# A change to a kernel

A Trainium2 kernel in raw Bass. Each change is traced through the code before it is run; then its result is given, and at the end why.

## The inputs

From the reference program:

~~~python
kernel_name = 'mk_seq_preln_d4_jaxref_r8_b746d8'
~~~

The reference program's inputs, by name, type and shape:

~~~text
L0_attn_x: float32 [8, 512, 128]
L0_attn_ln_gamma: float32 [128]
L0_attn_ln_beta: float32 [128]
L0_attn_w_qkv: float32 [128, 384]
L0_attn_b_qkv: float32 [384]
L0_attn_w_out: float32 [128, 128]
L0_attn_b_out: float32 [128]
L0_ffn_Wg: float32 [16, 128]
L0_ffn_bias_corr: float32 [16]
L0_ffn_W1: float32 [16, 64, 128]
L0_ffn_W2: float32 [16, 128, 64]
L0_ffn_Ws1: float32 [128, 128]
L0_ffn_Ws2: float32 [128, 128]
L1_attn_Wq: float32 [128, 128]
L1_attn_bq: float32 [128]
L1_attn_Wk: float32 [128, 128]
L1_attn_bk: float32 [128]
L1_attn_Wv: float32 [128, 128]
L1_attn_bv: float32 [128]
L1_attn_Wp: float32 [128, 128]
L1_attn_bp: float32 [128]
L1_ffn_Wqkv: float32 [384, 128]
L1_ffn_bqkv: float32 [384]
L1_ffn_Wo: float32 [128, 128]
L1_ffn_bo: float32 [128]
L1_ffn_g1: float32 [128]
L1_ffn_be1: float32 [128]
L1_ffn_g2: float32 [128]
L1_ffn_be2: float32 [128]
L1_ffn_Wg: float32 [8, 128]
L1_ffn_W1: float32 [8, 128, 512]
L1_ffn_b1: float32 [8, 512]
L1_ffn_W2: float32 [8, 512, 128]
L1_ffn_b2: float32 [8, 128]
L2_attn_W_in: float32 [128, 512]
L2_attn_conv_w: float32 [256, 4]
L2_attn_conv_b: float32 [256]
L2_attn_W_x: float32 [256, 33]
L2_attn_w_dt: float32 [256]
L2_attn_b_dt: float32 [256]
L2_attn_A_log: float32 [256, 16]
L2_attn_D: float32 [256]
L2_attn_W_out: float32 [256, 128]
L2_ffn_gate_w: float32 [8, 128]
L2_ffn_expert_bias: float32 [8]
L2_ffn_w_up: float32 [8, 512, 128]
L2_ffn_w_down: float32 [8, 128, 512]
L3_attn_Wq: float32 [128, 128]
L3_attn_bq: float32 [128]
L3_attn_Wk: float32 [128, 128]
L3_attn_bk: float32 [128]
L3_attn_Wv: float32 [128, 128]
L3_attn_bv: float32 [128]
L3_attn_Wo: float32 [128, 128]
L3_ffn_Wr: float32 [8, 128]
L3_ffn_A: float32 [8, 64, 128]
L3_ffn_Bw: float32 [8, 128, 64]
~~~

## The kernel

This version passes the check below. Parts that the changes do not touch are left out, as marked.

~~~python
from contextlib import ExitStack
import concourse.bass as bass
import numpy as np
from concourse import mybir
F32 = mybir.dt.float32
BF16, I32 = mybir.dt.bfloat16, mybir.dt.int32
ALU = mybir.AluOpType
ACT = mybir.ActivationFunctionType
AX = mybir.AxisListType
P = 128
B, T, C = 8, 512, 128
NT = T // P
# ... lines 13 to 34 left out
SB, SH, SD = 8, 4, 32
DI, DS, DC = 256, 16, 4
NCH = DI // P
# ... lines 38 to 41 left out
ROW = C + 1
# ... lines 43 to 49 left out
PACK_C = [("win", 512), ("convw", 8), ("convb", 2), ("convr", 1024), ("wxd", 256), ("wxp", 192),
# ... lines 51 to 62 left out
        self.tensor, self.at, o = tensor, {}, 0
# ... lines 64 to 118 left out
def build(nc, x, pa, pb, pc, pd, pk, pkb, w1e, w2e, wa3, wb3, unused, out):
    top = ExitStack()
    with top:
# ... lines 122 to 126 left out
        banks = top.enter_context(nc.psum_tensor("banks", [P, 2, 4, 512], F32))
# ... lines 128 to 139 left out
        def buffers(ctx, tag, whole=True, words=ROOM):
            names = {"y": [P, NT, C], "h": [P, NT, C], "base": [P, NT, C], "hT": [P, T],
# ... lines 142 to 237 left out
        def norm_gpsimd(st, gp, t=0.0):
# ... lines 239 to 251 left out
        def attention_all(tag, xres, w, scale, causal=False, corners=False, swapped=None, double=None, bo=None,
                          load=None, store=None, mixed=None, gated=None):
            wq, wk, wv, wo, bq, bk, bv = w
            with ExitStack() as ctx:
# ... lines 256 to 263 left out
                hT, hT2, oT, onorm = room("hT", [P, T]), room("hT2", [P, T]), room("oT", [P, T]), room("onorm", [P, NT, C])
# ... lines 265 to 267 left out
                if gated:
                    wr, wup, wdown, out_view = gated
# ... lines 270 to 280 left out
                def S(name):
                    if name not in used:
                        used[name] = pool[len(used)]
                    return used[name]
# ... lines 285 to 289 left out
                def begin(b):
                    return 64.0 * b - lead_in
# ... lines 292 to 307 left out
                if gated:
# ... lines 309 to 345 left out
                def vector_maxima(dve):
                    for g in range(NGB):
                        for c in range(8):
# ... lines 349 to 352 left out
                            dve.tensor_reduce(both[:, :, c], m_bank(u)[:, :, 0:keys[c % NT]], AX.X,
# ... lines 354 to 372 left out
                def vector_first(dve):
# ... lines 374 to 388 left out
                    for n, (name, swap) in enumerate((("q", "qs"), ("k", "ks"))):
                        yield s_mark((swap if swapped else name, 0)) + 0.2
                        own, rest = q32[:, n, :], r32[:, n, :]
# ... lines 392 to 404 left out
                        link(dve, dve.tensor_tensor(rest, own, parts[:, 0, n], ALU.subtract))
                        link(dve, dve.tensor_copy(parts[:, 1, n], rest))
                        i = dve.tensor_tensor(parts[:, 2, n], rest, parts[:, 1, n], ALU.subtract)
# ... lines 408 to 441 left out
                def vector_gated(dve):
                    link = links["vector"]
                    for b in range(B):
# ... lines 445 to 461 left out
                        link(dve, dve.tensor_reduce(m1, logits, AX.X, ALU.max))
                        link(dve, dve.tensor_tensor(eq, logits, m1.broadcast_to([P, E8]), ALU.is_equal))
                        link(dve, dve.tensor_tensor(v, eq, kc("ramp8"), ALU.mult))
                        link(dve, dve.tensor_reduce(place[:, 0:1], v, AX.X, ALU.max))
                        link(dve, dve.tensor_tensor(eq, v, place[:, 0:1].broadcast_to([P, E8]), ALU.is_equal))
                        link(dve, dve.scalar_tensor_tensor(second, eq, -3e38, logits, ALU.mult, ALU.add))
                        link(dve, dve.tensor_reduce(m2, second, AX.X, ALU.max))
# ... lines 469 to 473 left out
                        link(dve, dve.tensor_reduce(place[:, 1:2], v, AX.X, ALU.max))
# ... lines 475 to 505 left out
                def scalar_gated(act):
                    for b in range(B):
# ... lines 508 to 512 left out
                        for j in range(NT):
                            i = act.activation(ly[:, j, :], xres[:, b, j, :], ACT.Identity, bias=lsmall[:, 3, j:j + 1],
# ... lines 515 to 753 left out
                def scalar_places(act):
                    for u in places:
# ... lines 756 to 760 left out
                        if n:
                            act.activation(Ks[:, 0, pair, :], s_bank(u), ACT.Identity, bias=last_one[:, 0:1]).then_inc(S("s_read"), 1)
# ... lines 763 to 771 left out
                def scalar_batch(act, b):
# ... lines 773 to 776 left out
                    if double:
                        act.activation(hT[:, :], s_bank(("turn", b)), ACT.Identity, bias=double[1],
                                       scale=double[0]).then_inc(S("s_read"), 1)
                    else:
                        act.activation(hT[:, :], s_bank(("turn", b)), ACT.Copy).then_inc(S("s_read"), 1)
# ... lines 782 to 784 left out
                    for name in names:
                        to, n, bias = targets[name]
# ... lines 787 to 792 left out
                        if b == 0 and not swapped:
                            act.activation(parts[:, 0, n, :], s_bank((name, b)), ACT.Identity, bias=bias)
                        act.activation(to[:, n, :], s_bank((name, b)), ACT.Identity, bias=bias).then_inc(S("s_read"), 1)
# ... lines 796 to 800 left out
                def sync_set(sp):
                    yield begin(0) - 1.0
                    if load is not None:
                        x_in, tables, tables_in, rest, rest_in = load
# ... lines 805 to 808 left out
                        for a in range(0, rest.shape[1], 2048):
                            n = min(rest.shape[1], a + 2048)
                            sp.dma_start(rest[:, a:n], rest_in[:, a:n]).then_inc(S("rest_loaded"), 16)
                        yield begin(B) + 20.0
                        sp.wait_ge(S("rest_loaded"), 16 * -(-rest.shape[1] // 2048))
# ... lines 814 to 966 left out
                def tensor_batch(pe, b):
# ... lines 968 to 974 left out
                    for name in names:
# ... lines 976 to 978 left out
                        pe.matmul(s_bank((name, b)), weights[name], hT[:, :], start=True, stop=True).then_inc(S("s_written"), 1)
                    yield m_at["v", b]
                    m_free(pe, ("v", b))
                    for j in range(NT):
                        i = pe.matmul(m_bank(("v", b))[:, 0, j * P:(j + 1) * P], hT[:, j * P:(j + 1) * P], wv, start=True, stop=True)
# ... lines 984 to 1005 left out
                if gated:
# ... lines 1007 to 1015 left out
        def rank(st, dve, big, vals, n, ranks, t=NT):
# ... lines 1017 to 1024 left out
            link(dve, dve.tensor_reduce(ranks, gt, AX.X, ALU.add))
# ... lines 1026 to 1060 left out
        def moe0(st, wa, tag):
            buf, link = st.buf, st.chain["vector"]
            bank = banks[:, st.index]
            x_sb, y_sb, hT = buf["x"], buf["y"], buf["hT"]
# ... lines 1065 to 1072 left out
            def vector(dve):
# ... lines 1074 to 1077 left out
                dve.tensor_copy(hT[:, :], bank[:, 0, :]).then_inc(S("hT_ready"), 1)
# ... lines 1079 to 1115 left out
                link(dve, dve.tensor_reduce(tot, wsel, AX.X, ALU.add))
# ... lines 1117 to 1154 left out
            def tensor(pe):
# ... lines 1156 to 1160 left out
                for j in range(NT):
                    i = pe.matmul(bank[:, 3, j * E0:(j + 1) * E0], hT[:, j * P:(j + 1) * P], wa("wg0"),
                                  start=True, stop=True)
                i.then_inc(S("logits"), 1)
                for c in range(9):
# ... lines 1166 to 1169 left out
                    pe.matmul(bank[:, 1 + c % 2, :], w, hT[:, :], start=True, stop=True).then_inc(S("hidden"), 1)
# ... lines 1171 to 1219 left out
        def experts(st, S, t0, share, func, w_up, w_down, weight, acc, hbuf, logits_read):
            bank, hT = banks[:, st.index], st.buf["hT"]
# ... lines 1222 to 1226 left out
            def tensor(pe):
                def up(n):
                    if n >= 2:
                        pe.wait_ge(S("acted"), n - 1)
                    pe.matmul(bank[:, n % 2, :], w_up[:, n * P:(n + 1) * P], hT[:, :],
# ... lines 1232 to 1280 left out
        def units_all(x_view, hold_view, wb, run):
            with ExitStack() as ctx:
# ... lines 1283 to 1286 left out
                hT, oT, h2T, qkT = room("hT", [P, 2, T]), room("oT", [P, 2, T]), room("h2T", [P, 2, T]), room("qkT", [P, 2, 2, T])
# ... lines 1288 to 1297 left out
                def S(name):
                    if name not in used:
                        used[name] = pool[len(used)]
                    return used[name]
# ... lines 1302 to 1307 left out
                def begin(n):
                    return UNIT * n
# ... lines 1310 to 1367 left out
                def vector_core(dve, n):
                    t, r = begin(n), n % 2
                    for head in range(SH):
# ... lines 1371 to 1374 left out
                        link(dve, dve.tensor_reduce(mx[:, r, head], Sc[:, head, :].rearrange("p (j k) -> p j k", j=NT), AX.X, ALU.max))
# ... lines 1376 to 1410 left out
                def vector_route(dve, n):
# ... lines 1412 to 1417 left out
                    link(dve, dve.tensor_reduce(best[:, :], logits, AX.X, ALU.max))
# ... lines 1419 to 1421 left out
                    link(dve, dve.tensor_reduce(first[:, :], eq[:, :, :], AX.X, ALU.max))
# ... lines 1423 to 1432 left out
                    link(dve, dve.tensor_reduce(slot[:, :], pos[:, :, :], AX.X, ALU.add))
# ... lines 1434 to 1462 left out
                def scalar_unit(act, n):
# ... lines 1464 to 1468 left out
                    read(act.activation(hT[:, r, :], M_of("y", n), ACT.Copy), "y", n)
                    for i, name in enumerate(("q", "k")):
# ... lines 1471 to 1474 left out
                        read(act.activation(qkT[:, r, i, :], M_of(name, n), ACT.Identity, bias=wb("cols")[:, i:i + 1]), name, n)
# ... lines 1476 to 1480 left out
                def scalar_exps(act, n):
                    t, r = begin(n), n % 2
                    for head in range(SH):
# ... lines 1484 to 1487 left out
                        for j in range(NT):
                            i = act.activation(prob[:, r, head, j * P:(j + 1) * P], Sc[:, head, j * P:(j + 1) * P], ACT.Exp,
                                               bias=neg[:, r, head, j:j + 1], scale=float(SD) ** -0.5)
# ... lines 1491 to 1499 left out
                def tensor_unit(pe, n):
# ... lines 1501 to 1505 left out
                    for name, weight in (("q", "wq"), ("k", "wk")):
# ... lines 1507 to 1509 left out
                        written(pe.matmul(M_of(name, n), wb(weight), hT[:, r, :], start=True, stop=True), name, n)
                    yield t + MARKS["v"]
                    wait_free(pe, "v", n)
                    for j in range(NT):
                        i = pe.matmul(M_of("v", n)[:, j * P:(j + 1) * P], hT[:, r, j * P:(j + 1) * P], wb("wv"),
# ... lines 1515 to 1596 left out
        def blocks_all(tag, blocks, func, w_rows, run, bias):
            columns = 2 * FF + (NF + C if bias else 0)
            with ExitStack() as ctx:
                def room(name, shape, dt=F32):
                    return sb(ctx, tag + name, shape, dt)
                RING = 8
# ... lines 1603 to 1610 left out
                def S(name):
                    if name not in used:
                        used[name] = pool[len(used)]
                    return used[name]
# ... lines 1615 to 1619 left out
                def vector_starts(dve):
# ... lines 1621 to 1628 left out
                    link(dve, dve.tensor_reduce(nb, over, AX.X, ALU.add))
                    pairs = table[:, 0:E8 * E8].rearrange("p (e k) -> p e k", e=E8)
                    link(dve, dve.tensor_tensor(pairs, nb.unsqueeze(1).broadcast_to([P, E8, E8]), tri(E8), ALU.mult))
                    link(dve, dve.tensor_reduce(cbx, pairs, AX.X, ALU.add))
# ... lines 1633 to 1638 left out
                    link(dve, dve.tensor_reduce(ex, past, AX.X, ALU.add))
# ... lines 1640 to 1642 left out
                    link(dve, dve.tensor_reduce(gone, past, AX.X, ALU.add))
# ... lines 1644 to 1688 left out
                def tensor_ups(pe):
                    for j in range(blocks):
                        yield at(j) + 2.6
                        pe.wait_ge(S("yT"), j + 1)
                        if j >= 3:
                            pe.wait_ge(S("acted"), NF * (j - 2) if bias else j - 2)
# ... lines 1695 to 1698 left out
                def tensor_downs(pe):
                    for j in range(blocks):
                        yield at(j) + 7.0
                        pe.wait_ge(S("acted"), NF * (j + 1) if bias else j + 1)
                        if j >= 2:
                            pe.wait_ge(S("evicted"), j - 1)
                        for f in range(NF):
                            i = pe.matmul(D[:, j % 2, 0:C], hb[:, j % 3, f * P:(f + 1) * P],
                                          wbuf[:, j % RING, FF + f * C:FF + (f + 1) * C], start=f == 0, stop=f == NF - 1)
                        i.then_inc(S("down"), 1)
                def scalar_blocks(act):
                    for j in range(blocks):
                        yield at(j) + 3.9
                        act.wait_ge(S("up"), j + 1)
                        if j >= 3:
                            act.wait_ge(S("down"), j - 2)
                        if not bias:
                            act.activation(hb[:, j % 3, :], U[:, j % 3, :], func).then_inc(S("acted"), 1)
                            continue
                        for f in range(NF):
                            act.activation(hb[:, j % 3, f * P:(f + 1) * P], U[:, j % 3, f * P:(f + 1) * P], func,
                                           bias=wbuf[:, j % RING, 2 * FF + f:2 * FF + f + 1]).then_inc(S("acted"), 1)
                def vector_turns(dve):
                    for j in range(blocks):
                        yield at(j) + 1.0
                        dve.wait_ge(S("turned"), j + 1)
                        if j >= 3:
                            dve.wait_ge(S("up"), j - 2)
                        dve.tensor_copy(yT[:, j % 3, :], Tn[:, j % 2, 0:P]).then_inc(S("yT"), 1)
                def vector_out(dve):
                    for j in range(blocks):
                        yield at(j) + 8.5
                        dve.wait_ge(S("down"), j + 1)
                        if j >= 4:
                            wait_back(dve, j - 4)
                        if bias:
                            i = dve.tensor_tensor(ob[:, j % 4, :], D[:, j % 2, 0:C], wbuf[:, j % RING, 2 * FF + NF:columns],
                                                  ALU.add)
                        else:
                            i = dve.tensor_copy(ob[:, j % 4, :], D[:, j % 2, 0:C])
                        i.then_inc(S("evicted"), 1)
                def all_lanes(name, eng):
                    if name == "vector":
                        return [vector_starts(eng), vector_turns(eng), vector_out(eng)]
                    if name == "gpsimd":
                        return [gpsimd_back(eng)]
                    if name == "scalar":
                        return [scalar_blocks(eng)]
                    if name == "tensor":
                        return [tensor_turns(eng), tensor_ups(eng), tensor_downs(eng)]
                    return [sync_blocks(eng)]
                run_lanes(all_lanes)
        run_counts = sb(top, "run_counts", [P, 2, E8])
        w_c = sb(top, "w_c", [P, width(PACK_C)])
        with ExitStack() as ctx:
            w_b = sb(ctx, "w_b", [P, width(PACK_B)])
            wb = Pieces(w_b, PACK_B)
            load_weights([(w_b, pb)], [(w_c, pc)])
# ... lines 1757 to 1763 stand in the diff
                    return sb(ctx, "m_" + name, shape, dt)
                xs, zs, dt, dtx = (room(n, [P, 2, NCH, T]) for n in ("xs", "zs", "dt", "dtx"))
                mag, pos, q = (room(n, [P, NCH, T]) for n in ("mag", "pos", "q"))
                NQ = len(QUADS)
                sq, shift = room("sq", [P, NQ, NCH, T]), room("shift", [P, NQ])
                u, h, hc = room("u", [P, 3, NCH, T]), room("h", [P, 4, T]), room("hc", [P, 6, T])
                cs, yf = room("cs", [P, 4, T]), room("yf", [P, NCH, T])
                hT, y = room("hT", [P, DC - 1 + T]), room("y", [P, NT, C])
                back_in, hold_in = room("back_in", [P, B, NT, C]), room("hold_in", [P, B, NT, C])
                stats1, mom1, small1 = (room(n, [P, 2, *s]) for n, s in (("stats1", (NT, 6)), ("mom1", (NT, 2)),
                                                                         ("small1", (4, NT))))
                G, mid, rest = room("G", [96, 2, T], BF16), room("mid", [96, T], BF16), room("rest", [96, T])
                stats, mom, small = room("stats", [P, NT, 6]), room("mom", [P, 2, NT, 2]), room("small", [P, 2, 4, NT])
                flat = banks.rearrange("p a b t -> p (a b) t")
                Y, R, A, X = flat[:, 0:2, :], flat[:, 2:4, :], flat[:, 4:6, :], flat[:, 6:8, :]
                used = {}
                def S(name):
                    if name not in used:
                        used[name] = pool[len(used)]
                    return used[name]
                link = Chain(S("vector_chain"))
                def at(k):
                    return 90.0 + STEP * k
                def begin(b):
                    return at(DS * b) - LEAD
                def vector_scan(dve):
                    def inputs(k):
                        b = k // DS
                        dve.wait_ge(S("b_spread"), k + 1)
                        if k % DS == 0:
                            dve.wait_ge(S("dtx_ready"), b + 1)
                        if k >= 3:
                            dve.wait_ge(S("scanned"), NCH * (k - 2))
                        dve.tensor_tensor(u[:, k % 3], dtx[:, b % 2], R[:, k % 2, :].unsqueeze(1).broadcast_to([P, NCH, T]),
                                          ALU.mult).then_inc(S("u_ready"), 1)
                    for k in range(DS * B + 1):
                        if k < DS * B:
                            yield at(k) - 3.0
                            inputs(k)
                        if k:
                            for c in range(NCH):
                                yield at(k - 1) + 1.2 * (c + 1)
                                n = NCH * (k - 1) + c
                                dve.wait_ge(S("u_ready"), k)
                                dve.wait_ge(S("decayed"), n + 1)
                                if n >= 4:
                                    dve.wait_ge(S("weighed"), n - 3)
                                dve.tensor_tensor_scan(h[:, n % 4, :], A[:, c, :], u[:, (k - 1) % 3, c, :], 0.0,
                                                       ALU.mult, ALU.add).then_inc(S("scanned"), 1)
                def vector_prepare(dve):
                    yield 0.0
                    taps = wc("convr").rearrange("p (k d) -> p k d", k=DC)
                    dve.tensor_tensor(taps, taps, wc("win")[:, 0:DI].unsqueeze(1).broadcast_to([P, DC, DI]),
                                      ALU.mult).then_inc(S("taps"), 1)
                    dve.wait_ge(S("a_exped"), 1)
                    dve.tensor_scalar(acoef[:, :], acoef[:, :], -1.0, None, ALU.mult).then_inc(S("a_ready"), 1)
                def gpsimd_prepare(gp):
                    yield 0.0
                    for n in range(NQ):
                        i = gp.memset(shift[:, n:n + 1], QUADS[n][1])
                    i.then_inc(S("shifts"), 1)
                def scalar_prepare(act):
                    yield 0.0
                    act.activation(acoef[:, :], wc("alog"), ACT.Exp).then_inc(S("a_exped"), 1)
# ... lines 1828 to 1835 stand in the diff
                    if b >= 2:
                        dve.wait_ge(S("end_moments"), b - 1)
                    for j in range(NT):
                        i = dve.bn_stats(stats1[:, b % 2, j, :], g[:, j, :])
                    link(dve, i)
                    if b >= 2:
                        dve.wait_ge(S("end_shift"), b - 1)
                    for j in range(NT):
# ... lines 1844 to 1849 stand in the diff
                    dve.tensor_tensor(xres[:, b], g, xres[:, b], ALU.add).then_inc(S("x_ready"), 1)
                def gpsimd_end(gp, b):
                    own = small1[:, b % 2]
                    yield end_at(b) - 0.3
                    gp.wait_ge(S("end_loaded_%d" % b), 48)
                    gp.tensor_tensor(xres[:, b], xres[:, b], rep(wc("be2")), ALU.add).then_inc(S("end_based"), 1)
                    yield end_at(b) + 2.5
                    gp.wait_ge(S("end_moments"), b + 1)
                    if b >= 2:
                        gp.wait_ge(S("end_scaled"), b - 1)
                    gp.tensor_scalar(own[:, 0], mom1[:, b % 2, :, 1], EPS, None, ALU.add).then_inc(S("end_step"), 1)
                    gp.wait_ge(S("end_step"), 3 * b + 1)
                    gp.tensor_tensor(own[:, 1], own[:, 0], mhalf[:, :], ALU.pow).then_inc(S("end_step"), 1)
                    gp.wait_ge(S("end_step"), 3 * b + 2)
                    gp.tensor_tensor(own[:, 2], mom1[:, b % 2, :, 0], own[:, 1], ALU.mult).then_inc(S("end_step"), 1)
                    gp.wait_ge(S("end_step"), 3 * b + 3)
# ... lines 1866 to 1872 stand in the diff
                    i.then_inc(S("end_scaled"), 1)
                def vector_batch(dve, b):
                    t = begin(b)
                    yield t
                    dve.wait_ge(S("x_ready"), b + 1)
                    if b:
                        dve.wait_ge(S("moments"), b)
                    for j in range(NT):
                        i = dve.bn_stats(stats[:, j, :], xres[:, b, j, :])
                    i.then_inc(S("counted"), 1)
                    yield t + 0.6
                    dve.wait_ge(S("counted"), b + 1)
                    if b >= 2:
                        dve.wait_ge(S("scaled"), b - 1)
                    for j in range(NT):
                        i = dve.bn_aggr(mom[:, b % 2, j, :], stats[:, j, :])
                    i.then_inc(S("moments"), 1)
                    yield t + 47.5
                    dve.wait_ge(S("high_part"), b + 1)
                    if b:
                        dve.wait_ge(S("parted"), b)
                    dve.tensor_tensor(rest[:, :], X[0:96, 0, :], G[:, b % 2, :], ALU.subtract).then_inc(S("rest"), 1)
                    for n in range(NQ):
                        yield t + POLY[n]
                        dve.wait_ge(S("squared"), NQ * b + n + 1)
                        if n == 0 and b:
                            dve.wait_ge(S("soft"), b)
                        if n:
                            dve.wait_ge(S("poly"), (NQ - 1) * b + n)
                        i = dve.scalar_tensor_tensor(q[:, :, :], sq[:, n], QUADS[n][2], q[:, :, :] if n else mag[:, :, :],
                                                     ALU.add, ALU.mult)
                        i.then_inc(S("poly" if n < NQ - 1 else "powers"), 1)
                    yield t + SOFT
                    dve.wait_ge(S("powers"), b + 1)
                    dve.wait_ge(S("pos_ready"), b + 1)
                    if b >= 2:
# ... lines 1909 to 1914 stand in the diff
                    if b:
                        dve.wait_ge(S("out_projected"), b)
                    for c in range(NCH):
                        i = dve.scalar_tensor_tensor(yf[:, c, :], xs[:, b % 2, c, :], wc("dcol")[:, c:c + 1], Y[:, c, :],
                                                     ALU.mult, ALU.add)
                    i.then_inc(S("y_read"), 1)
                    yield end + 13.0
                    dve.wait_ge(S("out_projected"), b + 1)
                    dve.tensor_tensor(xres[:, b, :, :], xres[:, b, :, :], tiles(X[:, 1, :]), ALU.add).then_inc(S("done"), 1)
                    if b == B - 1:
                        dve.wait_ge(S("done"), B)
                def gpsimd_scan(gp):
                    for n in range(NCH * DS * B):
                        k, c = divmod(n, NCH)
                        yield at(k) + 1.2 * (c + 2)
                        gp.wait_ge(S("scanned"), n + 1)
                        if c == 0:
                            gp.wait_ge(S("c_taken"), k + 1)
                        if n >= 6:
                            gp.wait_ge(S("summed"), n - 5)
                        gp.tensor_tensor(hc[:, n % 6, :], h[:, n % 4, :], cs[:, k % 4, :],
                                         ALU.mult).then_inc(S("weighed"), 1)
                def gpsimd_batch(gp, b):
                    t = begin(b)
                    if b == 0:
                        yield t
                        gp.memset(hT[:, 0:DC - 1], 0.0).then_inc(S("padded"), 1)
                    own = small[:, b % 2]
                    yield t + 1.5
                    gp.wait_ge(S("moments"), b + 1)
                    if b >= 2:
                        gp.wait_ge(S("normed"), b - 1)
                    gp.tensor_scalar(own[:, 0], mom[:, b % 2, :, 1], EPS, None, ALU.add).then_inc(S("norm_step"), 1)
                    gp.wait_ge(S("norm_step"), 3 * b + 1)
                    gp.tensor_tensor(own[:, 1], own[:, 0], mhalf[:, :], ALU.pow).then_inc(S("norm_step"), 1)
                    gp.wait_ge(S("norm_step"), 3 * b + 2)
                    gp.tensor_tensor(own[:, 2], mom[:, b % 2, :, 0], own[:, 1], ALU.mult).then_inc(S("norm_step"), 1)
                    gp.wait_ge(S("norm_step"), 3 * b + 3)
                    gp.tensor_scalar(own[:, 3], own[:, 2], -1.0, None, ALU.mult).then_inc(S("scaled"), 1)
                    yield t + 59.8
                    gp.wait_ge(S("mid_part"), b + 1)
                    if b:
                        gp.wait_ge(S("weighed"), NCH * (DS * b - 3))
                    else:
                        gp.wait_ge(S("end_shift"), B)
                    gp.tensor_tensor(G[64:96, b % 2, :], rest[64:96, :], mid[64:96, :],
# ... lines 1961 to 1971 stand in the diff
                def scalar_scan(act):
                    for k in range(DS * B):
                        b = k // DS
                        yield at(k) - 5.5
                        act.wait_ge(S("c_spread"), k + 1)
                        if k >= 4:
                            act.wait_ge(S("weighed"), NCH * (k - 3))
                        act.activation(cs[:, k % 4, :], R[:, (k + 1) % 2, :], ACT.Copy).then_inc(S("c_taken"), 1)
                        for c in range(NCH):
                            yield at(k) + 1.2 * (c + 1) - 3.4
                            n = NCH * k + c
                            if n == 0:
                                act.wait_ge(S("a_ready"), 1)
                            if k % DS == 0 and c == 0:
                                act.wait_ge(S("soft"), b + 1)
                            if n >= 2:
                                act.wait_ge(S("scanned"), n - 1)
                            act.activation(A[:, c, :], dt[:, b % 2, c, :], ACT.Exp,
                                           scale=acoef[:, c * DS + k % DS:c * DS + k % DS + 1]).then_inc(S("decayed"), 1)
                def scalar_batch(act, b):
                    t, own = begin(b), small[:, b % 2]
                    yield t + 5.2
                    act.wait_ge(S("scaled"), b + 1)
                    if b:
                        act.wait_ge(S("turned"), b)
                    for j in range(NT):
                        i = act.activation(y[:, j, :], xres[:, b, j, :], ACT.Identity, bias=own[:, 3, j:j + 1],
                                           scale=own[:, 1, j:j + 1])
                    i.then_inc(S("normed"), 1)
# ... lines 2001 to 2017 stand in the diff
                        act.wait_ge(S("c_spread"), DS * (b - 1))
                    act.activation(G[:, b % 2, :], X[0:96, 0, :], ACT.Copy).then_inc(S("high_part"), 1)
                    act.wait_ge(S("dt_projected"), b + 1)
                    if b:
                        act.wait_ge(S("powers"), b)
                    for c in range(NCH):
                        i = act.activation(mag[:, c, :], X[:, 1, :], ACT.Abs, bias=wc("bdt")[:, c:c + 1],
                                           scale=wc("wdt")[:, c:c + 1])
                    i.then_inc(S("mag_ready"), 1)
                    yield t + 49.2
                    if b:
                        act.wait_ge(S("soft"), b)
                    for c in range(NCH):
                        i = act.activation(pos[:, c, :], X[:, 1, :], ACT.Relu, bias=wc("bdt")[:, c:c + 1],
                                           scale=wc("wdt")[:, c:c + 1])
                    i.then_inc(S("pos_ready"), 1)
                    act.wait_ge(S("mag_ready"), b + 1)
                    act.activation(mag[:, :, :], mag[:, :, :], ACT.Exp, scale=-1.0).then_inc(S("e_ready"), 1)
                    for n in range(NQ):
                        if n in (1, 3):
                            yield t + (53.2 if n == 1 else 57.2)
                        if n == 0:
                            act.wait_ge(S("e_ready"), b + 1)
                            act.wait_ge(S("shifts"), 1)
                        act.activation(sq[:, n], mag[:, :, :], ACT.Square, bias=shift[:, n:n + 1],
                                       scale=QUADS[n][0]).then_inc(S("squared"), 1)
# ... lines 2044 to 2049 stand in the diff
                        if n == 0:
                            pe.wait_ge(S("parted"), b + 1)
                        if k:
                            pe.wait_ge(S("c_taken"), k)
                        pe.matmul(R[:, k % 2, :], kb("sel32", 96)[:, n:n + 1].broadcast_to([96, P]), G[:, b % 2, :],
                                  start=True, stop=True).then_inc(S("b_spread"), 1)
                    for k in range(DS * B):
                        b, n = divmod(k, DS)
                        if k == 0:
                            yield at(k) - 8.2
                            spread_b(0)
                        yield at(k) - 5.6
                        if k:
                            pe.wait_ge(S("u_ready"), k)
                        pe.matmul(R[:, (k + 1) % 2, :], kb("sel32", 96)[:, DS + n:DS + n + 1].broadcast_to([96, P]),
                                  G[:, b % 2, :], start=True, stop=True).then_inc(S("c_spread"), 1)
                        if k < DS * B - 1:
                            yield at(k) - 4.2
                            spread_b(k + 1)
                def tensor_sums(pe):
                    for k in range(DS * B):
                        b, n = divmod(k, DS)
                        for c in range(NCH):
                            yield at(k) + 6.8 + 1.2 * c
                            if n == 0 and b:
                                pe.wait_ge(S("y_read"), b)
                            pe.wait_ge(S("weighed"), NCH * k + c + 1)
                            pe.matmul(Y[:, c, :], ident, hc[:, (NCH * k + c) % 6, :], start=n == 0, stop=n == DS - 1,
                                      skip_group_check=True).then_inc(S("summed"), 1)
                def tensor_batch(pe, b):
                    t = begin(b)
# ... lines 2081 to 2087 stand in the diff
                        yield t + 10.6 + 4.0 * (n // 2) + 2.4 * (n % 2)
                        if n == 0:
                            pe.wait_ge(S("hT_ready"), b + 1)
# ... lines 2091 to 2123 stand in the diff
                                          wc("wout")[:, c * P:(c + 1) * P], start=c == 0, stop=c == NCH - 1)
                    i.then_inc(S("out_projected"), 1)
                def sync_loads(sp):
                    tensor, src = later
                    n = tensor.shape[1]
                    for b in range(B):
                        yield float(b)
                        for own, view in zip((back_in, hold_in, xres), views):
                            sp.dma_start(own[:, b, :, :], view[:, b, :, :]).then_inc(S("end_loaded_%d" % b), 16)
                    for a in range(0, n, 2048):
                        yield 20.0 + a / 1000
                        sp.dma_start(tensor[:, a:min(n, a + 2048)], src[:, a:min(n, a + 2048)]).then_inc(S("later_loaded"), 16)
                    sp.wait_ge(S("later_loaded"), 16 * -(-n // 2048))
                def all_lanes(name, eng):
                    if name == "vector":
                        return [vector_prepare(eng), vector_scan(eng)] + [part(eng, b) for b in range(B) for part in (vector_end, vector_batch)]
                    if name == "gpsimd":
                        return [gpsimd_prepare(eng), gpsimd_scan(eng)] + [part(eng, b) for b in range(B) for part in (gpsimd_end, gpsimd_batch)]
                    if name == "scalar":
                        return [scalar_prepare(eng), scalar_scan(eng)] + [part(eng, b) for b in range(B) for part in (scalar_end, scalar_batch)]
                    if name == "tensor":
                        return [tensor_scan(eng), tensor_sums(eng)] + [tensor_batch(eng, b) for b in range(B)]
                    return [sync_loads(eng)]
                run_lanes(all_lanes)
        def route_all(xres, w, weights, run):
            with ExitStack() as ctx:
                def room(name, shape, dt=F32):
                    return sb(ctx, "r_" + name, shape, dt)
                ydat, hT = room("ydat", [P, 2, B, NT, ROW]), room("hT", [P, 2, T])
                stats, mom, small = room("stats", [P, 2, NT, 6]), room("mom", [P, 2, NT, 2]), room("small", [P, 2, 4, NT])
                lg, cols = room("lg", [P, 2, 7, NT, E8]), room("cols", [P, 2, 10, NT])
                mask, both = room("mask", [P, 2, 2, NT, E8], BF16), room("both", [P, 2, NT, E8], BF16)
                at_row, slots = room("at_row", [P, 2, 2, NT]), room("slots", [P, B, 2, NT], I32)
                flat = banks.rearrange("p a b t -> p (a b) t")
                used = {}
                def S(name):
                    if name not in used:
                        used[name] = pool[len(used)]
                    return used[name]
                link = Chain(S("vector_chain"))
                row = [P, NT, E8]
                def begin(b):
                    return 9.0 * b
                def vector_set(dve):
                    yield 0.0
                    dve.tensor_copy(run, kc("region")).then_inc(S("counted"), 1)
                    dve.tensor_copy(ydat.rearrange("p k b j c -> p (k b j) c")[:, :, C:ROW].bitcast(I32),
                                    w("ids").bitcast(I32).unsqueeze(2)).then_inc(S("numbered"), 1)
                def vector_batch(dve, b):
                    t, r = begin(b), b % 2
                    yield t
                    if b >= 2:
                        dve.wait_ge(S("scaled"), b - 1)
# ... lines 2177 to 2186 left out
                    dve.tensor_copy(hT[:, r, :], flat[:, 2 * r, :]).then_inc(S("hT_ready"), 1)
# ... lines 2188 to 2196 left out
                    link(dve, dve.tensor_reduce(top, l, AX.X, ALU.max))
# ... lines 2198 to 2200 left out
                    link(dve, dve.tensor_reduce(total, e, AX.X, ALU.add))
                    link(dve, dve.reciprocal(inv, total))
                    link(dve, dve.tensor_tensor(p, e, wide(inv), ALU.mult))
                    link(dve, dve.tensor_reduce(m1, p, AX.X, ALU.max))
                    link(dve, dve.tensor_tensor(eq, p, wide(m1), ALU.is_equal))
                    link(dve, dve.tensor_tensor(v, eq, ramp, ALU.mult))
                    link(dve, dve.tensor_reduce(first, v, AX.X, ALU.max))
                    link(dve, dve.tensor_tensor(mask[:, r, 0], v, wide(first), ALU.is_equal))
                    link(dve, dve.scalar_tensor_tensor(p, mask[:, r, 0], -2.0, p, ALU.mult, ALU.add))
                    link(dve, dve.tensor_reduce(m2, p, AX.X, ALU.max))
                    link(dve, dve.tensor_tensor(eq, p, wide(m2), ALU.is_equal))
                    link(dve, dve.tensor_tensor(v, eq, ramp, ALU.mult))
                    link(dve, dve.tensor_reduce(second, v, AX.X, ALU.max))
# ... lines 2214 to 2231 left out
                    for k in range(2):
                        link(dve, dve.tensor_tensor(lg[:, r, k], pos, mask[:, r, k], ALU.mult))
                        link(dve, dve.tensor_reduce(at_row[:, r, k], lg[:, r, k], AX.X, ALU.add))
# ... lines 2235 to 2257 left out
                def scalar_batch(act, b):
# ... lines 2259 to 2261 left out
                    for j in range(NT):
                        i = act.activation(ydat[:, 0, b, j, 0:C], xres[:, b, j, :], ACT.Identity, bias=small[:, r, 3, j:j + 1],
# ... lines 2264 to 2270 left out
                def tensor_batch(pe, b):
# ... lines 2272 to 2281 left out
                    for j in range(NT):
                        i = pe.matmul(flat[:, 2 * r + 1, j * E8:(j + 1) * E8], hT[:, r, j * P:(j + 1) * P], w("gw"),
# ... lines 2284 to 2303 left out
        with ExitStack() as ctx:
            wc = Pieces(w_c, PACK_C)
            acoef = sb(ctx, "acoef", [P, NCH * DS])
# ... lines 2307 to 2311 left out
            mamba_all(xres, wc, wc("convr"), acoef, views, (w_d, pd))
# ... lines 2313 to 2316 left out
            attention_all("a3_", xres, (wd("wq3"), wd("wk3"), wd("wv3"), wd("wo3"), c3[:, 0:1], c3[:, 1:2], wd("bv3")),
                          float(HD) ** -0.5, corners=True,
                          mixed=(rows_back[0:BACK, :].rearrange("(k b t p) c -> p k b t c", k=2, b=B, p=P), weights),
                          gated=(wd("wr3"), wa3, wb3, out_b))
# ... lines 2321 to 2346 left out
    same = np.where(p[None, :] % 16 == p[:, None] % 16, 0.0, NEG)
# ... lines 2348 to 2371 left out
def kernel(**inputs):
# ... lines 2373 to 2416 left out
    pc = {
        "win": a["L2_attn_W_in"], "convw": chunked(a["L2_attn_conv_w"]), "convb": chunked(a["L2_attn_conv_b"]),
# ... lines 2419 to 2446 left out
~~~

## The check

Each version is built for the chip and then run in the instruction-level simulator with its race detector on. The run must end, and the outputs must be finite and agree with the reference within bounds. A version can fail by a data race, a semaphore race, a deadlock, NaN or inf, wrong values, a read of memory that it has not written, or a refusal by the build. The simulator fills memory that was never written with NaN and refuses most reads of bytes that still belong to an earlier tile.

## Change 1, to the kernel above

~~~diff
--- before.py
+++ after.py
@@ -1757,7 +1757,7 @@
             units_all(x1, x2, wb, run_counts[:, 0])
             blocks_all("b_", BLOCKS_1, ACT.Relu, w1e, run_counts[:, 0], True)
         def mamba_all(xres, wc, wconv, acoef, views, later):
-            STEP, LEAD = 4.0, 70.0
+            STEP, LEAD, ENDS_ACT = 4.0, 70.0, 4
             POLY, SOFT = (53.5, 55.5, 56.8, 58.9), 60.2
             with ExitStack() as ctx:
                 def room(name, shape, dt=F32):
@@ -1828,8 +1828,8 @@
                 def end_at(b):
                     return 1.0 if b == 0 else begin(0) + 2.0 + 3.0 * (b - 1)
                 def vector_end(dve, b):
-                    g = back_in[:, b]
-                    yield end_at(b)
+                    g, own = back_in[:, b], small1[:, b % 2]
+                    yield 3.0 if b == 1 else end_at(b)
                     dve.wait_ge(S("end_loaded_%d" % b), 48)
                     dve.tensor_tensor(g, g, hold_in[:, b], ALU.add).then_inc(S("end_summed"), 1)
                     dve.wait_ge(S("end_summed"), b + 1)
@@ -1844,6 +1844,11 @@
                         i = dve.bn_aggr(mom1[:, b % 2, j, :], stats1[:, b % 2, j, :])
                     i.then_inc(S("end_moments"), 1)
                     yield end_at(b) + 5.5
+                    if b >= ENDS_ACT:
+                        dve.wait_ge(S("end_shift"), b + 1)
+                        for j in range(NT):
+                            i = dve.tensor_scalar(g[:, j, :], g[:, j, :], own[:, 1, j:j + 1], own[:, 3, j:j + 1], ALU.mult, ALU.add)
+                        i.then_inc(S("end_scaled"), 1)
                     dve.wait_ge(S("end_scaled"), b + 1)
                     link(dve, dve.tensor_tensor(g, g, rep(wc("g2")), ALU.mult))
                     dve.wait_ge(S("end_based"), b + 1)
@@ -1866,7 +1871,9 @@
                     gp.tensor_scalar(own[:, 3], own[:, 2], -1.0, None, ALU.mult).then_inc(S("end_shift"), 1)
                 def scalar_end(act, b):
                     g, own = back_in[:, b], small1[:, b % 2]
-                    yield end_at(b) + 4.0
+                    yield 5.0 if b == 0 else begin(0) + 8.0 + 2.0 * b
+                    if b >= ENDS_ACT:
+                        return
                     act.wait_ge(S("end_shift"), b + 1)
                     for j in range(NT):
                         i = act.activation(g[:, j, :], g[:, j, :], ACT.Identity, bias=own[:, 3, j:j + 1], scale=own[:, 1, j:j + 1])
@@ -1909,6 +1916,10 @@
                         dve.wait_ge(S("decayed"), NCH * DS * (b - 1))
                         dve.wait_ge(S("dtx_ready"), b - 1)
                     dve.tensor_tensor(dt[:, b % 2], pos[:, :, :], q[:, :, :], ALU.add).then_inc(S("soft"), 1)
+                    if b == 0:
+                        dve.wait_ge(S("soft"), 1)
+                        dve.wait_ge(S("silu"), 2)
+                        dve.tensor_tensor(dtx[:, 0], dt[:, 0], xs[:, 0], ALU.mult).then_inc(S("dtx_ready"), 1)
                     end = at(DS * (b + 1))
                     yield end + 6.5
                     dve.wait_ge(S("summed"), NCH * DS * (b + 1))
@@ -1961,11 +1972,12 @@
                                      ALU.subtract).then_inc(S("parted"), 1)
                     yield t + 60.1
                     gp.wait_ge(S("parted"), b + 1)
-                    gp.wait_ge(S("soft"), b + 1)
-                    gp.wait_ge(S("silu"), 4 * b + 2)
-                    if b >= 2:
-                        gp.wait_ge(S("u_ready"), DS * (b - 1))
-                    gp.tensor_tensor(dtx[:, b % 2], dt[:, b % 2], xs[:, b % 2], ALU.mult).then_inc(S("dtx_ready"), 1)
+                    if b:
+                        gp.wait_ge(S("soft"), b + 1)
+                        gp.wait_ge(S("silu"), 4 * b + 2)
+                        if b >= 2:
+                            gp.wait_ge(S("u_ready"), DS * (b - 1))
+                        gp.tensor_tensor(dtx[:, b % 2], dt[:, b % 2], xs[:, b % 2], ALU.mult).then_inc(S("dtx_ready"), 1)
                     yield at(DS * (b + 1)) + 7.5
                     gp.wait_ge(S("y_read"), b + 1)
                     gp.tensor_tensor(yf[:, :, :], yf[:, :, :], zs[:, b % 2], ALU.mult).then_inc(S("gated"), 1)
@@ -2001,17 +2013,12 @@
                     yield t + 9.2
                     act.wait_ge(S("turned"), b + 1)
                     act.activation(hT[:, DC - 1:DC - 1 + T], X[:, 0, :], ACT.Copy).then_inc(S("hT_ready"), 1)
-                    for n in range(4):
-                        if n % 2 == 0:
-                            yield t + (29.2, 37.2)[n // 2]
-                        if n == 2 and b >= 2:
-                            act.wait_ge(S("gated"), b - 1)
-                        act.wait_ge(S("in_projected"), 4 * b + n + 1)
-                        target, c = (xs, n) if n < 2 else (zs, n - 2)
-                        if n < 2 and b >= 2:
+                    yield t + 29.2
+                    for c in range(NCH):
+                        act.wait_ge(S("in_projected"), 4 * b + c + 1)
+                        if b >= 2:
                             act.wait_ge(S("y_read"), b - 1)
-                        bias = wc("convb")[:, c:c + 1] if n < 2 else 0.0
-                        act.activation(target[:, b % 2, c, :], X[:, c, :], ACT.Silu, bias=bias).then_inc(S("silu"), 1)
+                        act.activation(xs[:, b % 2, c, :], X[:, c, :], ACT.Silu, bias=wc("convb")[:, c:c + 1]).then_inc(S("silu"), 1)
                     yield t + 45.2
                     act.wait_ge(S("bc_projected"), b + 1)
                     if b >= 2:
@@ -2044,6 +2051,12 @@
                     act.wait_ge(S("rest"), b + 1)
                     act.activation(G[32:64, b % 2, :], rest[32:64, :], ACT.Copy)
                     act.activation(mid[64:96, :], rest[64:96, :], ACT.Copy).then_inc(S("mid_part"), 1)
+                    yield t + 63.0
+                    if b >= 2:
+                        act.wait_ge(S("gated"), b - 1)
+                    for c in range(NCH):
+                        act.wait_ge(S("in_projected"), 4 * b + NCH + c + 1)
+                        act.activation(zs[:, b % 2, c, :], X[:, c, :], ACT.Silu, bias=0.0).then_inc(S("silu"), 1)
                 def tensor_scan(pe):
                     def spread_b(k):
                         b, n = divmod(k, DS)
@@ -2081,7 +2094,7 @@
                     yield t + 7.0
                     pe.wait_ge(S("normed"), b + 1)
                     if b:
-                        pe.wait_ge(S("rest"), b)
+                        pe.wait_ge(S("silu"), 4 * b - 1)
                     turn(pe, y, X[:, 0, :]).then_inc(S("turned"), 1)
                     for n in range(NCH * DC):
                         c, d = divmod(n, DC)
@@ -2091,33 +2104,34 @@
                             if b == 0:
                                 pe.wait_ge(S("padded"), 1)
                                 pe.wait_ge(S("taps"), 1)
+                        if n == DC and b:
+                            pe.wait_ge(S("silu"), 4 * b)
                         if n == DC and b >= 2:
                             pe.wait_ge(S("done"), b - 1)
                         i = pe.matmul(X[:, c, :], wconv[:, d * DI + c * P:d * DI + (c + 1) * P], hT[:, d:d + T],
                                       start=d == 0, stop=d == DC - 1)
                         if d == DC - 1:
                             i.then_inc(S("in_projected"), 1)
-                    for c in range(NCH):
-                        yield t + 31.1 + 1.9 * c
-                        pe.wait_ge(S("silu"), 4 * b + c + 1)
-                        pe.matmul(X[:, c, :], wc("win")[:, DI + c * P:DI + (c + 1) * P], hT[:, DC - 1:DC - 1 + T],
-                                  start=True, stop=True).then_inc(S("in_projected"), 1)
                     yield t + 39.0
-                    pe.wait_ge(S("silu"), 4 * b + 3)
+                    pe.wait_ge(S("silu"), 4 * b + 2)
                     for c in range(NCH):
                         i = pe.matmul(X[0:96, 0, :], wc("wxp")[:, c * 96:(c + 1) * 96], xs[:, b % 2, c, :],
                                       start=c == 0, stop=c == NCH - 1)
                     i.then_inc(S("bc_projected"), 1)
                     yield t + 41.0
-                    pe.wait_ge(S("silu"), 4 * b + 4)
                     for c in range(NCH):
                         i = pe.matmul(X[:, 1, :], wc("wxd")[:, c * P:(c + 1) * P], xs[:, b % 2, c, :],
                                       start=c == 0, stop=c == NCH - 1)
                     i.then_inc(S("dt_projected"), 1)
+                    for c in range(NCH):
+                        yield t + 59.0 + 1.9 * c
+                        pe.wait_ge(*((S("rest"), b + 1), (S("pos_ready"), b + 1))[c])
+                        pe.matmul(X[:, c, :], wc("win")[:, DI + c * P:DI + (c + 1) * P], hT[:, DC - 1:DC - 1 + T],
+                                  start=True, stop=True).then_inc(S("in_projected"), 1)
                     yield at(DS * (b + 1)) + 9.0
                     pe.wait_ge(S("gated"), b + 1)
                     if b < B - 1:
-                        pe.wait_ge(S("pos_ready"), b + 2)
+                        pe.wait_ge(S("silu"), 4 * (b + 2))
                     for j in range(NT):
                         for c in range(NCH):
                             i = pe.matmul(X[:, 1, j * P:(j + 1) * P], yf[:, c, j * P:(j + 1) * P],
~~~

### Trace

1. Hunks in order.
 - Constants: `ENDS_ACT = 4`.
 - `vector_end`: first yield 3.0 for b==1. For b>=4 Vector scales `g` with `own[:,1]`, `own[:,3]` and increments `end_scaled`.
 - `scalar_end`: yield 5.0 or `begin(0)+8+2b`, return for b>=4.
 - `vector_batch`: for b==0 Vector writes `dtx[:,0]` and increments `dtx_ready`.
 - `gpsimd_batch`: that product only for b>=1.
 - `scalar_batch`: the xs Silus stay at t+29.2. The zs Silus move to t+63 and read X banks 0 and 1.
 - `tensor_batch`: turn waits `silu` 4b-1, n==DC waits `silu` 4b, z matmuls move to t+59 and t+60.9 behind `rest` and `pos_ready`, bc waits `silu` 4b+2, and the out projection waits `silu` 4(b+2).

2. Times: `begin(b)` = 90+64b-70 = 20+64b, so t=20, 84, 148, ... and the scan of batch b starts at t+70. `end_at` = 1, 22, 25, 28, 31, 34, 37, 40. `run_lanes` is left out; its use is taken to be a merge by yielded time.

3. Can `end_scaled` be met by different increments? ACT gives 1..4 (b=0..3) and Vector gives 5..8. Vector's increment for b=4 sits at 36.5, after its own `wait_ge(end_scaled, 4)` for b=3 at 33.5. The increments are totally ordered. GpSimd's `wait_ge(end_scaled, b-1)` for b=6 wants 5, which only Vector's b=4 can supply.

4. Does the end part deadlock?
 - Vector at 27.5 (b=1) waits `end_scaled` 2, from ACT at 30. Before that ACT has 25.2 (`scaled` 1, GpSimd 21.5, from Vector's moments at 20.6) and 29.2 (`turned` 1, PE 27). None needs Vector past 27.5.
 - Vector 30.5 wants ACT 32, which wants `end_shift` 3, GpSimd 27.5, which wants `end_moments` 3, Vector 25.
 - Vector 33.5 wants ACT 34, then GpSimd 30.5, which wants `end_moments` 4 (Vector 28) and `end_scaled` 2 (ACT 30).
 - Vector 36.5 (b=4) wants `end_shift` 5, GpSimd 33.5, which wants Vector 31 and ACT 32.
 - GpSimd 42.5 (b=7) wants `end_scaled` 6, Vector 39.5, which wants `end_shift` 6, GpSimd 36.5. Every edge points backward.

5. Vector b=1 at 3.0: it writes `stats1[:,1]` and `mom1[:,1]`, both unused before, after `end_loaded_1`. `end_summed` rises in the order b=0 (1.0), b=1 (3.0), so `wait_ge(end_summed, 2)` means b=1. It does not touch `xres`.

6. Is the new `tensor_scalar` legal and correct? Both scalars are fp32 `[P,1]`, as the Trainium skill's VectorE page requires of two pointer scalars (same dtype). The value is g*rstd + (-mean*rstd), the same as ACT's scale and bias. `end_shift` b+1 follows `own[:,1]` through the `end_step` waits. The in-place write of `g` follows `bn_stats`, which `link` closed. The next multiply of `g` waits `end_scaled` b+1, Vector's own completion, so the same-engine read-after-write is covered. GpSimd overwrites this parity of `small1` only after `end_scaled` b-1, which now counts Vector's reads too.

7. `dtx` for b=0: Vector waits `soft` 1 and `silu` 2; dt and xs are both written by then. Is `dtx_ready` ordered between engines? GpSimd's first increment (b=1) waits `soft` 2, which Vector issues after the b=0 product on its FIFO. So value 1 is Vector's and 2 is GpSimd's. At b=2, dt[:,0] is rewritten after `dtx_ready` 1, and dtx[:,0] after `u_ready` 16. The scan reads it after `wait_ge(dtx_ready, 1)`. The product sits at 80.2 and the first scan input at 87.

8. Counts of `silu`: batch b gives 4b+1, 4b+2 (xs, t+29.2) and 4b+3, 4b+4 (zs, t+63), before batch b+1's at t+93.2. `in_projected`: conv gives 4b+1 and 4b+2, z gives 4b+3 and 4b+4; PE reaches the conv of b+1 later. zs waits `4b + NCH + c + 1` = 4b+3, 4b+4, which match.

9. Bank X0 over a batch: the turn waits `silu` 4b-1 (zs c=0 of b-1 read). The hT copy reads, conv waits `hT_ready`, xs Silu c=0 reads, bc waits `silu` 4b+2. The G copy reads, then `rest` reads after `high_part`. z c=0 waits `rest` b+1, so both readers are finished. The turn no longer waits `rest` b, but `silu` 4b-1 lies after it.

10. Bank X1: conv c=1 waits `silu` 4b and, for b>=2, `done` b-1. dt follows `silu` 4b+2. mag and pos read; z c=1 waits `pos_ready` b+1, a later ACT instruction than mag. The out projection of b-1 at t+79 waits `silu` 4(b+1), meaning zs c=1 of batch b has been read. For batch 0 that is 8, for batch 6 it is 32, the last value. Batch 7 skips the wait, and PE has already passed that point with batch 6. Does b=1 lack a needed `done`? The out projection of batch 0 is issued at 163, after conv c=1 of batch 1 at 102.6, so nothing is pending.

11. hT now lives until z at t+60.9. The next write waits `turned` b+2, and PE increments that after the z matmuls, since matmuls complete in program order.

12. The removed ordering: GpSimd's `gated` reads `zs[:, b % 2]` after only `y_read` b+1. Formerly zs was finished before dt projection. Is it still ordered? ACT issues zs at t+63 and then `cs` for k=16b at t+64.5, incrementing `c_taken`. `weighed` waits that, `summed` waits `weighed`, `y_read` waits `summed` 32(b+1), and `gated` waits `y_read`. The Trainium skill's PSUM page calls the ScalarE queue strict FIFO, and the completion of `cs` follows zs. The reuse of zs at b>=2 waits `gated` b-1, covering batch b-2.

13. Cycle around z? PE t+59 wants Vector t+47.5, and PE t+60.9 wants ACT t+49.2. ACT t+63 wants PE t+60.9 and, for b>=2, `gated` at t+13.5. PE before t+60.9 holds `c_spread` for k=16b-1 (t+60.4, wants Vector's u at t+59) and sums for k=16b-4 at t+60.8 (wants GpSimd t+56.4). PE t+61.8 wants `c_taken` 16b, from ACT t+60.5, ahead of the zs pair, and `parted`, from `mid_part` at about t+57.2. No cycle forms. At b=0 the same items hold without the older-batch waits.

14. `pe.wait_ge(*((S("rest"), b + 1), (S("pos_ready"), b + 1))[c])` subscripts first and then unpacks, giving a legal pair for c=0 and 1. No new semaphore name or buffer appears, so space is unchanged. xs reuse keeps `y_read` b-1.

15. Weighing: no fault was found. The riskiest new access is GpSimd's read of zs, closed by ACT's order zs then `cs` and the chain `c_taken`, `weighed`, `summed`, `y_read`. What remains is the unseen lane merger. The forecast is a pass.

Verdict before the run: it passes the check (chance of passing: 88 in 100).

### Result

The version passed the check. It also gave the right result on a Trainium2 chip.

## Why change 1 passed

A near version failed with a data race:

~~~text
RaceCondition: Serialization hazard (Pool instruction with Q7 core 0 reading SBUF partitions 64-79 then Pool instruction with Q7 core 4 reading SBUF partitions 64-79): the earlier instruction is Pool instruction #581 and engine Pool is only synchronized with Pool instructions through #580 when the current instruction issues; two Q7 cores both reading, or both writing, the same 16 SBUF partitions at the same time can corrupt data and hang the Pool engine (seen on trn2 hardware). Make the Pool engine wait for the earlier instruction's completion before it issues the current one.
Earlier instruction:
[cut]
~~~

From that version to this one:

~~~diff
--- before.py
+++ after.py
@@ -1971,7 +1971,7 @@
                     gp.tensor_tensor(G[64:96, b % 2, :], rest[64:96, :], mid[64:96, :],
                                      ALU.subtract).then_inc(S("parted"), 1)
+                    yield t + 60.1
+                    gp.wait_ge(S("parted"), b + 1)
                     if b:
-                        yield t + 60.1
-                        gp.wait_ge(S("parted"), b + 1)
                         gp.wait_ge(S("soft"), b + 1)
                         gp.wait_ge(S("silu"), 4 * b + 2)
~~~

GpSimd's subtraction `gp.tensor_tensor(G[64:96, b % 2, :], rest[64:96, :], mid[64:96, :],` starts at partition 64, so Q7 core 0 serves 64-79. In a Pool instruction starting at partition 0, core 4 serves 64-79. The message states the rule: two cores both reading, or both writing, the same 16 partitions need Pool to wait for the earlier instruction's completion. The GPSIMD page adds that consecutive Pool instructions are no barrier between cores.

The product that used to follow on Pool moves to Vector for b == 0. The near version put `yield t + 60.1` and `gp.wait_ge(S("parted"), b + 1)` under `if b:`, so for batch 0 Pool had no wait on `parted` between its own subtraction and its next instruction. The message's core 0 and core 4 on 64-79, and Pool synchronized only through #580 while the earlier instruction is #581, fit this. It names no source line for the pair. By the yields, the later instruction is likely batch 1's `gp.tensor_scalar(own[:, 0], mom[:, b % 2, :, 1], EPS, ...)` at 84 + 1.5 = 85.5, before the first scan product at 92.4.

This version waits on `parted` for every b, at 80.1 for batch 0, although no product follows there. The kernel before the change had the same unconditional wait.

The trace in hindsight. No step reached the deciding point. Step 7 follows the `dtx` product from Pool to Vector, but does not ask what the remaining `parted` wait protects between Q7 cores; step 13 uses `parted` only as a wait of the tensor engine. The pass was forecast from other, mostly sound, checks.

Step 4 is false in "Every edge points backward": Vector at 27.5 waits for ACT at 30, Vector at 30.5 for ACT at 32, and Vector at 33.5 for ACT at 34. There is still no cycle, as the other edges listed there show.

Steps 2, 4 and 13 rest on the left-out merger, and step 6 on the left-out `Chain`. Step 13's time for `mid_part`, t+57.2, follows from printed lines: it comes after the last yield of the Square loop. The passing run settles the doubt about deadlock.

To carry over. When a Pool product is moved to another engine, check whether the wait ahead of it also separates a Pool instruction starting at partition 64 from the next one starting at partition 0, for every batch including the first.
